# A change to a kernel

A Trainium2 kernel in Tile. Each change is traced through the code before it is run; then its result is given, and at the end why.

## The inputs

From the reference program:

~~~python
kernel_name = 'mk_prb_d1_jaxref_r4_e43d69'
_drawn_inputs = setup_inputs
def setup_inputs(seed: int=0):
    np.random.seed(seed)
    _w = jnp.asarray
    def _L0_attn_setup():
        import jax, jax.numpy as jnp
        import numpy as np
        import math
        D_MODEL = 256
        NUM_HEADS = 16
        D_HEAD = D_MODEL // NUM_HEADS
        N_FREQ = D_HEAD // 2 + 1
        COMPRESSION_RATIO = 0.5
        def _spectral_filter(t, mask):
            tf = jnp.fft.rfft(t, axis=-1)
            tf = tf * mask
            return jnp.fft.irfft(tf, n=t.shape[-1], axis=-1).astype(t.dtype)
        key = jax.random.key(seed)
        k_x, k_qkv, k_out, k_b, k_m = jax.random.split(key, 5)
        B, S = (2, 512)
        x = jax.random.normal(k_x, (B, S, D_MODEL), dtype=jnp.float32)
        w_qkv = jax.random.normal(k_qkv, (D_MODEL, 3 * D_MODEL), dtype=jnp.float32) / math.sqrt(D_MODEL)
        w_out = jax.random.normal(k_out, (D_MODEL, D_MODEL), dtype=jnp.float32) / math.sqrt(D_MODEL)
        b_out = jax.random.normal(k_b, (D_MODEL,), dtype=jnp.float32) * 0.01
        init_logit = math.log(COMPRESSION_RATIO / (1.0 - COMPRESSION_RATIO))
        mask_logits = init_logit + 0.1 * jax.random.normal(k_m, (N_FREQ,), dtype=jnp.float32)
        return {'x': x, 'w_qkv': w_qkv, 'w_out': w_out, 'b_out': b_out, 'mask_logits': mask_logits}
    _L0_attn_in = _L0_attn_setup()
    def _L0_ffn_setup():
        import jax, jax.numpy as jnp
        import numpy as np
        import math
        BETA = 0.9
        THRESHOLD = 1.0
        NUM_STEPS = 5
        ALPHA = 2.0
        @jax.custom_vjp
        def spike_fn(u):
            return (u > 0).astype(u.dtype)
        def _spike_fwd(u):
            return (spike_fn(u), u)
        def _spike_bwd(u, g):
            s = jnp.pi / 2.0 * ALPHA * u
            return (g * (ALPHA / 2.0) / (1.0 + s * s),)
        spike_fn.defvjp(_spike_fwd, _spike_bwd)
        key = jax.random.key(seed)
        k1, k2, k3 = jax.random.split(key, 3)
        n_embd = 256
        x = jax.random.normal(k1, (4, 512, n_embd), dtype=jnp.float32)
        W_fc = jax.random.normal(k2, (4 * n_embd, n_embd), dtype=jnp.float32) / math.sqrt(n_embd)
        W_proj = jax.random.normal(k3, (n_embd, 4 * n_embd), dtype=jnp.float32) / math.sqrt(4 * n_embd)
        return {'x': x, 'W_fc': W_fc, 'W_proj': W_proj}
    _L0_ffn_in = _L0_ffn_setup()
    _d = {'L0_attn_x': _L0_attn_in['x'], 'L0_attn_w_qkv': _L0_attn_in['w_qkv'], 'L0_attn_w_out': _L0_attn_in['w_out'], 'L0_attn_b_out': _L0_attn_in['b_out'], 'L0_attn_mask_logits': _L0_attn_in['mask_logits'], 'L0_ffn_W_fc': _L0_ffn_in['W_fc'], 'L0_ffn_W_proj': _L0_ffn_in['W_proj']}
    _x0 = _d['L0_attn_x']
    _d['L0_attn_x'] = jax.random.normal(jax.random.fold_in(jax.random.key(seed), 1), (2, 2048, 256), dtype=_x0.dtype)
    del _x0
    return _d
def setup_inputs(seed=0):
    import zlib
    import numpy as np
    out = dict(_drawn_inputs(seed))
    spreads = {}
    factors = {'L0_attn_b_out': 7.009, 'L0_attn_mask_logits': 35.705}
    for name, (base, spread) in spreads.items():
        noise = np.random.default_rng([zlib.crc32(name.encode()), seed]).standard_normal(out[name].shape)
        drawn = base * np.exp(spread * noise) if base else spread * noise
        out[name] = jnp.asarray(drawn.astype(out[name].dtype))
    for name, factor in factors.items():
        out[name] = (out[name] * factor).astype(out[name].dtype)
    return out
~~~

## The kernel

This version passes the check below.

~~~python
from contextlib import ExitStack
import concourse.bass as bass
import concourse.tile as tile
from concourse import mybir
from concourse.bass import ds
from concourse.masks import make_identity
from concourse._compat import with_exitstack
F32 = mybir.dt.float32
F32R = mybir.dt.float32r
BF16 = mybir.dt.bfloat16
I32 = mybir.dt.int32
AF = mybir.ActivationFunctionType
ALU = mybir.AluOpType
AX = mybir.AxisListType
PSUM = bass.MemoryType.PSUM
DRAM = bass.MemoryType.DRAM
P = 128
B, S, D = 2, 2048, 256
H, DH = 16, 16
FF = 4 * D
NBLK = B * S // 512
NFP = FF // 256
VW = H * 17 + 15
EPS = 1e-5
HALF_UP = 65 / 128
MLIMIT_BITS = 0x42000000
@with_exitstack
def tile_spectral_attention_spiking_ffn(
    ctx: ExitStack,
    tc: tile.TileContext,
    x: bass.AP,
    wqk_t: bass.AP,
    wv: bass.AP,
    w_out: bass.AP,
    b_out: bass.AP,
    logits: bass.AP,
    wfc_t: bass.AP,
    wpr_t: bass.AP,
    dft: bass.AP,
    pick: bass.AP,
    blk: bass.AP,
    out: bass.AP,
):
    nc = tc.nc
    V, A, G, T, SP = nc.vector, nc.scalar, nc.gpsimd, nc.tensor, nc.sync
    ORDERED = {T.engine, A.engine, V.engine, G.engine, SP.engine}
    def f(t):
        return t.bitcast(F32)
    const = ctx.enter_context(tc.tile_pool(name="const", bufs=1))
    dram = ctx.enter_context(tc.tile_pool(name="dram", bufs=1, space=DRAM))
    ps2 = ctx.enter_context(tc.tile_pool(name="ps2", bufs=3, space=PSUM))
    ps1 = ctx.enter_context(tc.tile_pool(name="ps1", bufs=1, space=PSUM))
    def psum2():
        return ps2.tile([P, 2, 512], F32, tag="ps2", name="ps2")
    def psum1(tag):
        return ps1.tile([P, 512], F32, tag=tag, name=tag)
    qkd = [dram.tile([2, 4 * P, S], F32, tag=f"qkd{b}", name=f"qkd{b}") for b in range(B)]
    mhl = [dram.tile([H, 2, S], F32, tag=f"mhl{b}", name=f"mhl{b}") for b in range(B)]
    xtd = dram.tile([D, S], F32, tag="xtd", name="xtd")
    resd = dram.tile([B * S, D], F32, tag="resd", name="resd")
    atd = [[dram.tile([H, DH + 1, 1024], F32, tag=f"atd{b}{h}", name=f"atd{b}{h}") for h in range(2)]
           for b in range(B)]
    ident = const.tile([P, P], F32, tag="ident", name="ident")
    make_identity(nc, ident)
    vaug = [const.tile([P, S // P, VW], F32, tag=f"vaug{b}", name=f"vaug{b}") for b in range(B)]
    bias_o = const.tile([P, D], F32, tag="bias_o", name="bias_o")
    wo_h = const.tile([P, 2, D], F32R, tag="wo_h", name="wo_h")
    wo_l = const.tile([P, 2, D], F32R, tag="wo_l", name="wo_l")
    wfc_h = const.tile([P, 2, FF], F32R, tag="wfc_h", name="wfc_h")
    wfc_l = const.tile([P, 2, FF], F32R, tag="wfc_l", name="wfc_l")
    wpr_h = const.tile([P, 8, D], F32R, tag="wpr_h", name="wpr_h")
    wpr_l = const.tile([P, 8, D], F32R, tag="wpr_l", name="wpr_l")
    wl_h = const.tile([32, D], F32R, tag="wl_h", name="wl_h")
    wl_l = const.tile([32, D], F32R, tag="wl_l", name="wl_l")
    wqk_h = const.tile([P, 2, 512], F32R, tag="wqk_h", name="wqk_h")
    wqk_l = const.tile([P, 2, 512], F32R, tag="wqk_l", name="wqk_l")
    wv_h = const.tile([P, 2, D], F32R, tag="wv_h", name="wv_h")
    wv_l = const.tile([P, 2, D], F32R, tag="wv_l", name="wv_l")
    bk = const.tile([P, 64], BF16, tag="bk", name="bk")
    nm = [const.tile([64, 8], F32, tag=f"nm{b}", name=f"nm{b}") for b in range(B)]
    off = [const.tile([64, 4], F32, tag=f"off{b}", name=f"off{b}") for b in range(B)]
    qst = [const.tile([P, 1024], F32R, tag=f"qst{i}", name=f"qst{i}") for i in range(2)]
    kst = [const.tile([P, S], F32R, tag=f"kst{i}", name=f"kst{i}") for i in range(2)]
    wide = ctx.enter_context(tc.tile_pool(name="wide", bufs=6))
    def wide_tile(name):
        return wide.tile([P, 1024], F32, tag="wide", name=name)
    wa = tc.alloc_tile_pool(name="wa", bufs=1)
    wk = tc.alloc_tile_pool(name="wk", bufs=2)
    def load_x(n):
        t = wide_tile("x").rearrange("p (t d) -> p t d", d=D)
        SP.dma_start(t[:], x[n * 512:(n + 1) * 512, :].rearrange("(t p) d -> p t d", p=P))
        return t
    ordered = tc.manual_schedule(engines=ORDERED)
    ordered.__enter__()
    NA = NBLK // 2
    xs = {0: wide_tile("x").rearrange("p (t d) -> p t d", d=D)}
    for t in range(2):
        SP.dma_start(xs[0][:, 2 * t:2 * t + 2, :],
                     x[t * 256:(t + 1) * 256, :].rearrange("(t p) d -> p t d", p=P))
    lg = wa.tile([9, 1], F32, tag="lg", name="lg")
    A.dma_start(lg[:], logits[:])
    pk = wa.tile([9, P], F32, tag="pk", name="pk")
    A.dma_start(pk[:], pick[:])
    gd = wa.tile([P, P], F32, tag="gd", name="gd")
    A.dma_start(gd[:], dft[:])
    wraw = wa.tile([P, 4, D], F32, tag="wraw", name="wraw")
    SP.dma_start(wraw[:], wqk_t.rearrange("(m p) d -> p m d", p=P))
    wvr = wa.tile([P, 2, D], F32, tag="wvr", name="wvr")
    SP.dma_start(wvr[:], wv.rearrange("(c p) n -> p c n", p=P))
    xs[1] = load_x(1)
    bkf = wa.tile([P, 64], F32, tag="bkf", name="bkf")
    A.dma_start(bkf[:], blk[:])
    for n in range(2, NA):
        xs[n] = load_x(n)
    NB = S // 256
    xs[NB] = const.tile([P, 2, D], F32, tag="xnb", name="xnb")
    SP.dma_start(xs[NB][:], x[NB * 256:(NB + 1) * 256, :].rearrange("(t p) d -> p t d", p=P))
    MAGIC = 0x5F3759DF
    def moments(pool, tiles):
        nt = len(tiles)
        st = pool.tile([P, 10, 6], F32, tag="st", name="st")
        mv = pool.tile([P, 10, 2], F32, tag="mv", name="mv")
        sm = pool.tile([P, 4, 10], F32, tag="sm", name="sm")
        steps = []
        for t, xt in enumerate(tiles):
            steps.append(lambda t=t, xt=xt: (V.bn_stats(st[:, t, :], xt),
                                             V.bn_aggr(mv[:, t, :], st[:, t, :])))
        var, rt, t1, nmean = (sm[:, i, 0:nt] for i in range(4))
        def guess():
            V.tensor_scalar(var, mv[:, 0:nt, 1], EPS, None, ALU.add)
            V.tensor_scalar(nmean, mv[:, 0:nt, 0], -1.0, None, ALU.mult)
            V.tensor_scalar(rt.bitcast(I32), var.bitcast(I32), -0.5, float(MAGIC), ALU.mult, ALU.add)
        def refine():
            for _ in range(3):
                V.scalar_tensor_tensor(t1, rt, -0.5, rt, ALU.mult, ALU.mult)
                V.tensor_tensor(t1, t1, var, ALU.mult)
                V.scalar_tensor_tensor(rt, t1, 1.5, rt, ALU.add, ALU.mult)
        def apply(eng=G):
            for t, xt in enumerate(tiles):
                eng.tensor_scalar(xt, xt, nmean[:, t:t + 1], rt[:, t:t + 1], ALU.add, ALU.mult)
        return steps, [guess, refine], apply
    def rows(t):
        return [t[:, i, :] for i in range(t.shape[1])]
    def run(steps):
        for step in steps:
            step()
    xn = xs
    stats, solve0, apply0 = moments(wk, rows(xn[0]))
    run(stats)
    A.activation(lg[:], lg[:], AF.Exp, scale=-1.0)
    V.tensor_scalar(lg[:], lg[:], 1.0, None, ALU.add)
    V.reciprocal(lg[:], lg[:])
    pm = psum1("acc")
    T.matmul(pm[:, 0:1], pk[:], lg[:], start=True, stop=True)
    mg = wa.tile([P, P], F32, tag="mg", name="mg")
    mk = wa.tile([P, 1], F32, tag="mk", name="mk")
    V.tensor_copy(mk[:], pm[:, 0:1])
    V.tensor_scalar(mg[:], gd[:], mk[:], None, ALU.mult)
    pm = psum1("misc")
    T.matmul(pm[:, :P], gd[:], mg[:], start=True, stop=True)
    cf = wa.tile([P, P], F32, tag="cf", name="cf")
    A.copy(cf[:], pm[:, :P])
    run(solve0)
    apply0(V)
    stats, solve1, apply1 = moments(wk, rows(xn[1]))
    run(stats)
    def transpose_x(n, xt):
        pt = psum2()
        for c in range(2):
            for t in range(4):
                T.transpose(pt[:, c, t * P:(t + 1) * P], xt[:, t, c * P:(c + 1) * P], ident[:])
        xh = wk.tile([P, 2, 512], F32R, tag="xh", name="xh")
        xl = wk.tile([P, 2, 512], F32R, tag="xl", name="xl")
        A.copy(xh[:], pt[:])
        V.tensor_tensor(xl[:], pt[:], f(xh[:]), ALU.subtract)
        return xh, xl
    def join(n, xh, xl):
        if n < NA - 2:
            xf = wk.tile([P, 1024], F32, tag="xf", name="xf", bufs=1)
        else:
            xf = wide_tile("xf")
        v = xf.rearrange("p (c t) -> p c t", c=2)
        G.tensor_tensor(v, f(xh[:]), f(xl[:]), ALU.add)
        return v
    def store_x(n, v, eng):
        eng.dma_start(xtd[:, n * 512:(n + 1) * 512].rearrange("(c p) t -> p c t", p=P), v)
    tops = {}
    def qk(n, o, xh, xl, sq, between=None):
        b, blkn = n // 4, n % 4
        pq = psum2()
        for i in range(2):
            m = 2 * o + i
            k = 0
            for c in range(2):
                for w, r in ((wqk_h, xh), (wqk_l, xh), (wqk_h, xl)):
                    T.matmul(pq[:, i, :], w[:, c, m * P:(m + 1) * P], r[:, c, :],
                             start=(k == 0), stop=(k == 5))
                    k += 1
        if between is not None:
            between()
        hi = wk.tile([P, 2, 512], F32R, tag="qh", name="qh")
        lo = wk.tile([P, 2, 512], F32R, tag="ql", name="ql")
        A.activation(sq[:, 2 * o:2 * o + 2, :], pq[:], AF.Square)
        A.copy(hi[:], pq[:])
        V.tensor_tensor(lo[:], pq[:], f(hi[:]), ALU.subtract)
        for part, src in enumerate((hi, lo)):
            SP.dma_start(
                qkd[b][part, o * 256:(o + 1) * 256, blkn * 512:(blkn + 1) * 512].rearrange(
                    "(m p) t -> p m t", p=P), f(src[:]))
    def square_sums(b, n, os, pn, sq):
        for o in os:
            for m in range(2):
                T.matmul(pn[o * 32:(o + 1) * 32, :], bk[:, m * 32:(m + 1) * 32], sq[:, 2 * o + m, :],
                         start=(m == 0), stop=(m == 1))
        rows = slice(os[0] * 32, (os[-1] + 1) * 32)
        V.tensor_reduce(nm[b][rows, n:n + 1], pn[rows, :], AX.X, ALU.max)
    def norms(n, sq):
        pn = psum1("acc")
        square_sums(0, n, (0,) if n == NA - 1 else (0, 1), pn, sq)
        hl = wk.tile([H, 512], F32R, tag="hl", name="hl")
        A.copy(hl[:], pn[0:H, :])
        SP.dma_start(mhl[0][:, 0, n * 512:(n + 1) * 512], f(hl[:]))
    def largest(b, o, n):
        rows = slice(o * 32, (o + 1) * 32)
        V.tensor_reduce(off[b][rows, 0:1], nm[b][rows, 0:n], AX.X, ALU.max)
        pt = psum1("misc")
        T.transpose(pt[0:1, 0:32], off[b][rows, 0:1], ident[rows, rows])
        V.tensor_reduce(off[b][0:1, 1 + o:2 + o], pt[0:1, 0:32], AX.X, ALU.max)
    def key_row(b):
        gt = wide_tile("gt")[0:1, :]
        V.tensor_copy(gt.bitcast(F32R), off[b][0:1, 2:3].to_broadcast([1, 1024]))
        return gt
    def both(b):
        V.tensor_tensor(off[b][0:1, 3:4], off[b][0:1, 1:2], off[b][0:1, 2:3], ALU.add)
    def store_top(b, gt, eng=SP):
        for hf in range(2):
            eng.dma_start(mhl[b][:, 1, hf * 1024:(hf + 1) * 1024].unsqueeze(0),
                          gt.unsqueeze(1).to_broadcast([1, H, 1024]))
    def vproj(n, xh, xl):
        b, blkn = n // 4, n % 4
        pv = psum2()
        for t in range(4):
            k = 0
            for c in range(2):
                for w, r in ((wv_h, xh), (wv_l, xh), (wv_h, xl)):
                    T.matmul(pv[:, t // 2, (t % 2) * D:(t % 2 + 1) * D],
                             r[:, c, t * P:(t + 1) * P], w[:, c, :],
                             start=(k == 0 and t % 2 == 0), stop=(k == 5 and t % 2 == 1),
                             skip_group_check=True)
                    k += 1
            if t == 1:
                yield
        va = vaug[b][:, blkn * 4:(blkn + 1) * 4, :H * 17].rearrange(
            "p t (h d) -> p t h d", d=17)[:, :, :, :DH]
        A.copy(va, pv.rearrange("p a (t h d) -> p (a t) h d", t=2, d=DH))
    groups = [(b, hf, pr) for b in range(B) for hf in range(2) for pr in range(H // 2)]
    def load_offsets(gi, eng=SP):
        b, hf, pr = groups[gi]
        for i in range(2):
            eng.dma_start(f(qst[gi % 2][i * 64 + 48:i * 64 + 50, :]),
                          mhl[b][2 * pr + i, :, hf * 1024:(hf + 1) * 1024])
    def stack_queries(dst, src, eng):
        for part, o, n in ((0, 0, 2), (1, 2 * DH, 1)):
            v = src(part).unsqueeze(0)
            eng.dma_start(f(dst[o:o + n * DH, :]), v.to_broadcast([n] + list(v.shape[1:])) if n > 1 else src(part))
    def stack_keys(dst, src, eng):
        eng.dma_start(f(dst[0:2 * DH, :]), src(slice(0, 2)))
        eng.dma_start(f(dst[2 * DH:3 * DH, :]), src(0))
    def load_queries(gi, eng):
        b, hf, pr = groups[gi]
        for i in range(2):
            r = (2 * pr + i) * DH
            stack_queries(qst[gi % 2][i * 64:(i + 1) * 64, :],
                          lambda part: qkd[b][part, r:r + DH, hf * 1024:(hf + 1) * 1024], eng)
    def load_keys(gi, eng, cols=slice(0, S)):
        b, hf, pr = groups[gi]
        for i in range(2):
            r = 256 + (2 * pr + i) * DH
            stack_keys(kst[gi % 2][i * 64:(i + 1) * 64, cols],
                       lambda part: qkd[b][part, r:r + DH, cols], eng)
    for b in range(B):
        G.memset(vaug[b][:, :, H * 17:], 1.0)
        G.memset(vaug[b][:, :, :H * 17].rearrange("p t (h d) -> p t h d", d=17)[:, :, :, DH], 1.0)
    for i in range(2):
        G.memset(f(qst[i][:]), 0.0)
        G.memset(f(kst[i][:]), -1.0)
    pw = psum2()
    for c in range(2):
        for m in range(4):
            T.matmul(pw[:, c, m * P:(m + 1) * P], wraw[:, m, c * P:(c + 1) * P], cf[:],
                     start=(m == 0), stop=(m == 3), skip_group_check=True)
    A.copy(wqk_h[:], pw[:])
    V.tensor_tensor(wqk_l[:], pw[:], f(wqk_h[:]), ALU.subtract)
    xt = transpose_x(0, xn.pop(0))
    A.copy(wv_h[:], wvr[:])
    G.tensor_tensor(wv_l[:], wvr[:], f(wv_h[:]), ALU.subtract)
    V.tensor_copy(bk[:], bkf[:])
    run(solve1)
    apply1()
    sqs, xhl, xfs = {}, {}, {}
    late = []
    def all_keys():
        square_sums(0, NA - 1, (1,), psum1("acc"), sqs[NA - 1])
        late.append(vproj(NA - 2, *xhl[NA - 2]))
        next(late[0])
        largest(0, 1, NA)
        late.append(key_row(0))
        for i in range(2):
            SP.dma_start(f(qst[0][i * 64 + 49:i * 64 + 50, :]), late[1])
    for n in range(NA):
        xhl[n] = xt
        xh, xl = xt
        sqs[n] = wk.tile([P, 4, 512], BF16, tag="sq", name="sq")
        qk(n, 1, xh, xl, sqs[n])
        if n > 0:
            norms(n - 1, sqs.pop(n - 1))
        if n + 1 < NA:
            xt = transpose_x(n + 1, xn.pop(n + 1))
        if n < 2:
            stats, solve, apply = moments(wk, rows(xn[n + 2]))
            run(stats)
        qk(n, 0, xh, xl, sqs[n], all_keys if n == NA - 1 else None)
        if n < 2:
            run(solve)
            apply()
        if n == 1:
            load_queries(0, SP)
            load_keys(0, SP, slice(0, 1024))
        if n == 2:
            for i in range(2):
                SP.dma_start(f(qst[0][i * 64 + 48:i * 64 + 49, :]), mhl[0][i:i + 1, 0, 0:1024])
        if n < NA - 2:
            list(vproj(n, xh, xl))
        xfs[n] = join(n, xh, xl)
        if n < NA - 2:
            store_x(n, xfs.pop(n), G)
    next(late[0], None)
    norms(NA - 1, sqs.pop(NA - 1))
    last = vproj(NA - 1, *xhl[NA - 1])
    next(last)
    largest(0, 0, NA)
    both(0)
    store_top(0, late[1])
    next(last, None)
    ordered.__exit__(None, None, None)
    top = nc.values_load(off[0][0:1, 3:4].bitcast(I32))
    wk.release()
    wa.release()
    def exact_maxima(b):
        first = b * len(groups) // B
        q, k = qst[(first + 1) % 2], kst[(first + 1) % 2]
        with tc.tile_pool(name="gp", bufs=1) as gp:
            mx = gp.tile([P, S // P, 2], F32, tag="mx", name="mx")
            mm = gp.tile([P, S // P], F32, tag="mm", name="mm")
            mmh = gp.tile([P, S // P], F32R, tag="mmh", name="mmh")
            mml = gp.tile([P, S // P], F32R, tag="mml", name="mml")
            V.memset(f(q[32:64, :]), 0.0)
            with tc.For_i(0, H, 1) as h:
                stack_keys(k, lambda part: qkd[b][part, ds(h * DH + 256, DH), :], G)
                for hf in range(2):
                    stack_queries(q, lambda part: qkd[b][part, ds(h * DH, DH), hf * 1024:(hf + 1) * 1024], G)
                    for t in range(8):
                        for c in range(2):
                            pp = psum2()
                            for i in range(2):
                                kc = (2 * c + i) * 512
                                T.matmul(pp[:, i, :], q[0:64, t * P:(t + 1) * P], k[0:64, kc:kc + 512],
                                         start=True, stop=True)
                            V.tensor_reduce(mx[:, hf * 8 + t, c:c + 1], pp[:], AX.XY, ALU.max)
                V.tensor_reduce(mm[:], mx[:], AX.X, ALU.max)
                V.tensor_copy(mmh[:], mm[:])
                V.tensor_tensor(mml[:], mm[:], f(mmh[:]), ALU.subtract)
                for c, src in enumerate((mmh, mml)):
                    with nc.allow_non_contiguous_dma(reason="row maxima"):
                        G.dma_start(mhl[b][ds(h, 1), c, :].rearrange("o (t p) -> p (o t)", p=P),
                                     f(src[:]))
        load_offsets(first, G)
    with tc.If(top > MLIMIT_BITS):
        exact_maxima(0)
    wb = ctx.enter_context(tc.tile_pool(name="wb", bufs=2))
    ordered = tc.manual_schedule(engines=ORDERED)
    ordered.__enter__()
    prob, acc = {}, {}
    dve = []
    def scores(k, j):
        gi, c = divmod(k, S // P)
        sc = psum2()
        for i in range(2):
            r = slice(i * 64, (i + 1) * 64)
            T.matmul(sc[:, i, :], kst[gi % 2][r, c * P:(c + 1) * P],
                     qst[gi % 2][r, j * 512:(j + 1) * 512], start=True, stop=True)
        p = wide_tile("prob").rearrange("p (i t) -> p i t", i=2)
        A.activation(p, sc[:], AF.Exp)
        prob[k, j] = p
    def values(k):
        gi, c = divmod(k, S // P)
        b, hf, pr = groups[gi]
        if c == 0:
            acc[gi] = psum1("acc")
        for j in range(2):
            p = prob.pop((k, j))
            for i in range(2):
                ct = 2 * j + i
                h = 2 * pr + i
                T.matmul(acc[gi][ct * 32:(ct + 1) * 32, :], vaug[b][:, c, h * 17:h * 17 + 32],
                         p[:, i, :], start=(c == 0), stop=(c == S // P - 1))
        if c == S // P - 1 and gi + 1 < len(groups):
            o = wb.tile([P, 512], F32, tag="o", name="o", bufs=1)
            V.tensor_copy(o[:], acc.pop(gi)[:])
            for ct in range(4):
                j, i = divmod(ct, 2)
                SP.dma_start(atd[b][hf][2 * pr + i, :, j * 512:(j + 1) * 512],
                             o[ct * 32:ct * 32 + DH + 1, :])
            done.add(gi)
    done, stored = set(), set()
    def spikes(s, y):
        xx = wb.tile([P, 2, D], F32, tag="xx", name="xx", bufs=1)
        SP.dma_start(xx[:], x[s * 256:(s + 1) * 256, :].rearrange("(t p) d -> p t d", p=P))
        xv = xx.rearrange("p t d -> p (t d)")
        n = wb.tile([P, 512], F32, tag="n", name="n", bufs=1)
        st = {"mem": y}
        def first():
            V.tensor_scalar(n[:], y[:], 1.0, None, ALU.is_gt)
        def charge():
            st["u"] = wb.tile([P, 512], F32, tag="u", name="u", bufs=1)
            V.scalar_tensor_tensor(st["u"][:], st["mem"][:], 0.9, y[:], ALU.mult, ALU.add)
        def reset():
            nm = wb.tile([P, 512], F32, tag="mem", name="mem")
            V.scalar_tensor_tensor(nm[:], st["mem"][:], 1.0, st["u"][:], ALU.is_gt, ALU.subtract,
                                   reverse1=True)
            st["mem"] = nm
        def count():
            V.scalar_tensor_tensor(n[:], st["mem"][:], 1.0, n[:], ALU.is_gt, ALU.add)
        def last():
            V.scalar_tensor_tensor(xv, n[:], 0.2, xv, ALU.mult, ALU.add)
        def store():
            V.tensor_tensor(xx[:], xx[:], bias_o.unsqueeze(1).to_broadcast([P, 2, D]), ALU.add)
            SP.dma_start(resd[s * 256:(s + 1) * 256, :].rearrange("(t p) d -> p t d", p=P), xx[:])
            stored.add(s)
        return [first] + [charge, reset, count] * 4 + [last, store]
    def load_xt(s):
        t = wb.tile([P, 2, 256], F32, tag="xt", name="xt")
        SP.dma_start(t[:], xtd[:, s * 256:(s + 1) * 256].rearrange("(c p) t -> p c t", p=P))
        return t
    def split(t):
        xh = wb.tile([P, 2, 256], F32R, tag="xh", name="xh", bufs=1)
        xl = wb.tile([P, 2, 256], F32R, tag="xl", name="xl", bufs=1)
        G.tensor_scalar(xh[:], t[:], 1.0, 0.0, ALU.mult, ALU.add)
        G.tensor_tensor(xl[:], t[:], f(xh[:]), ALU.subtract)
        return xh, xl
    def load_rows(s):
        t = wb.tile([P, 2, 256], F32, tag="xt", name="xt")
        SP.dma_start(t[:], x[s * 256:(s + 1) * 256, :].rearrange("(t p) d -> p t d", p=P))
        normalize_rows(s, t, 2)
        return t
    def normalize_rows(s, t, wait):
        steps, solve, apply = moments(wb, rows(t))
        dve.extend([lambda: None] * wait + steps + solve + [apply, lambda: normal.add(s)])
    xtn, normal = {NB: xn.pop(NB)}, set()
    normalize_rows(NB, xtn[NB], 0)
    def fetch(s):
        if s is not None:
            xtn[s] = load_rows(s) if s >= NB else load_xt(s)
    def project(w_h, w_l, o, xh, xl, bank):
        for i in range(2):
            k = 0
            fo = (2 * o + i) * P
            for c in range(2):
                for w, r in ((w_h, xh), (w_l, xh), (w_h, xl)):
                    T.matmul(bank[:, i * 256:(i + 1) * 256], w[:, c, fo:fo + P], r[:, c, :],
                             start=(k == 0 and i == 0), stop=(k == 5 and i == 1),
                             skip_group_check=True)
                    k += 1
                if c == 0 or i == 0:
                    yield 3, False
    def qkv(s):
        while s not in normal:
            yield 0, True
        raw = xtn.pop(s)
        n = s - NB
        tk = slice(n * 256, (n + 1) * 256)
        pt = psum1("misc")
        for c in range(2):
            for t in range(2):
                T.transpose(pt[:, (2 * c + t) * P:(2 * c + t + 1) * P], raw[:, t, c * P:(c + 1) * P],
                            ident[:])
        xh = wb.tile([P, 2, 256], F32R, tag="xh", name="xh", bufs=1)
        xl = wb.tile([P, 2, 256], F32R, tag="xl", name="xl", bufs=1)
        V.tensor_copy(xh.rearrange("p a b -> p (a b)"), pt[:])
        V.tensor_tensor(xl.rearrange("p a b -> p (a b)"), pt[:], f(xh.rearrange("p a b -> p (a b)")),
                        ALU.subtract)
        yield 4, True
        sq = wb.tile([P, 4, 256], BF16, tag="sq", name="sq", bufs=1)
        for o in range(2):
            pq = psum1("misc")
            yield from project(wqk_h, wqk_l, o, xh, xl, pq)
            hi = wb.tile([P, 2, 256], F32R, tag="qh", name="qh")
            lo = wb.tile([P, 2, 256], F32R, tag="ql", name="ql")
            V.tensor_copy(hi.rearrange("p a b -> p (a b)"), pq[:])
            V.tensor_tensor(lo.rearrange("p a b -> p (a b)"), pq[:],
                            f(hi.rearrange("p a b -> p (a b)")), ALU.subtract)
            G.tensor_tensor(sq[:, 2 * o:2 * o + 2, :], f(hi[:]), f(hi[:]), ALU.mult)
            for part, src in enumerate((hi, lo)):
                SP.dma_start(qkd[1][part, o * 256:(o + 1) * 256, tk].rearrange("(m p) t -> p m t", p=P),
                             f(src[:]))
            yield 3, True
        pv = psum1("misc")
        for t in range(2):
            k = 0
            for c in range(2):
                for w, r in ((wv_h, xh), (wv_l, xh), (wv_h, xl)):
                    T.matmul(pv[:, t * D:(t + 1) * D], r[:, c, t * P:(t + 1) * P], w[:, c, :],
                             start=(k == 0 and t == 0), stop=(k == 5 and t == 1),
                             skip_group_check=True)
                    k += 1
                if c == 0 or t == 0:
                    yield 3, False
        va = vaug[1][:, 2 * n:2 * n + 2, :H * 17].rearrange("p t (h d) -> p t h d", d=17)[:, :, :, :DH]
        V.tensor_copy(va, pv.rearrange("p (t h d) -> p t h d", t=2, d=DH))
        yield 3, True
        pn = psum1("misc")
        square_sums(1, n, (0, 1), pn[:, 0:256], sq)
        hl = wb.tile([H, 256], F32R, tag="hl", name="hl", bufs=1)
        V.tensor_copy(hl[:], pn[0:H, 0:256])
        SP.dma_start(mhl[1][:, 0, tk], f(hl[:]))
        yield 2, True
        xtn[s] = (xh, xl)
    def all_offsets():
        for o in range(2):
            largest(1, o, NB)
            yield 1, True
        both(1)
        store_top(1, key_row(1))
        yield 1, True
    def feed_forward(s, nxt):
        if s < NB:
            xtn[s] = split(xtn[s])
        xh, xl = xtn.pop(s)
        fetch(nxt)
        hs = []
        late = None
        for fp in range(NFP):
            ph = psum1("misc")
            yield from project(wfc_h, wfc_l, fp, xh, xl, ph)
            h = wb.tile([P, 512], F32, tag="h", name="h")
            hh = wb.tile([P, 2, 256], F32R, tag=f"hh{fp}", name="hh", bufs=1)
            hl = wb.tile([P, 2, 256], F32R, tag=f"hl{fp}", name="hl", bufs=1)
            V.tensor_scalar(h[:], ph[:], 0.0, None, ALU.max)
            if late is not None:
                late()
            G.tensor_tensor(h[:], h[:], h[:], ALU.mult)
            G.tensor_scalar(hh.rearrange("p a b -> p (a b)"), h[:], 1.0, 0.0, ALU.mult, ALU.add)
            def late(h=h, hh=hh, hl=hl):
                V.tensor_tensor(hl.rearrange("p a b -> p (a b)"), h[:],
                                f(hh.rearrange("p a b -> p (a b)")), ALU.subtract)
            hs.append((hh, hl))
            yield 3, True
        yield from slot()
        yp = psum1("misc")
        for fo in range(8):
            hh, hl = hs[fo // 2]
            for t in range(2):
                for k, (h, w) in enumerate(((hh, wpr_h), (hh, wpr_l), (hl, wpr_h))):
                    T.matmul(yp[:, t * D:(t + 1) * D], h[:, fo % 2, t * P:(t + 1) * P], w[:, fo, :],
                             start=(fo == 0 and k == 0 and t == 0),
                             stop=(fo == 7 and k == 2 and t == 1), skip_group_check=True)
                if fo < 7 or t == 0:
                    yield 3, False
            if fo == 0:
                late()
        y = wb.tile([P, 512], F32, tag="y", name="y", bufs=1)
        V.tensor_copy(y[:], yp[:])
        dve.extend(spikes(s, y))
        yield 3, True
    def load_weights():
        pieces = [(wfc_t[c * P:(c + 1) * P, j * 512:(j + 1) * 512], wfc_h[:, c, j * 512:(j + 1) * 512],
                   wfc_l[:, c, j * 512:(j + 1) * 512], None) for j in range(2) for c in range(2)]
        pieces += [(wpr_t[j * 256:(j + 1) * 256, :], wpr_h[:, 2 * j:2 * j + 2, :],
                    wpr_l[:, 2 * j:2 * j + 2, :], 2) for j in range(4)]
        pieces += [(w_out, wo_h[:], wo_l[:], 2)]
        pieces += [(w_out[D - 32:, :], wl_h[:], wl_l[:], 0)]
        raws = {}
        def start(j):
            if j == len(pieces):
                SP.dma_start(bias_o[:], b_out.partition_broadcast(P))
            if j >= len(pieces):
                return
            src, hi, lo, nf = pieces[j]
            if j < 8:
                raw = wb.tile([P, 2, 256], F32R, tag=f"h{'hl'[j % 2]}{j // 2}", name="wraw", bufs=1)
                raw = f(raw.rearrange("p a b -> p (a b)"))
            else:
                raw = wb.tile([P, 512], F32, tag="h", name="wraw")[:]
            if nf is None:
                pass
            elif nf:
                raw = raw.rearrange("p (c n) -> p c n", c=nf)
                src = src.rearrange("(c p) n -> p c n", p=P)
            else:
                raw = raw[0:32, :D]
            SP.dma_start(raw, src)
            G.tensor_scalar(hi, raw, 1.0, 0.0, ALU.mult, ALU.add)
            raws[j] = raw
        def finish(j):
            src, hi, lo, nf = pieces[j]
            V.tensor_tensor(lo, raws.pop(j), f(hi), ALU.subtract)
            if j == 1:
                for i in range(8, 11):
                    start(i)
        for i in range(8):
            start(i)
        dve.extend([lambda: None] + [lambda j=j: finish(j) for j in range(len(pieces))])
    LAST = (B - 1, 1)
    def load_attention(b, hf, q, at, sm, rs):
        nh = 8 if (b, hf) != LAST else 6
        if nh < 8:
            V.memset(at[nh * DH:, 1, :], 0.0)
            V.memset(sm[nh * DH:, 1, :], 1.0)
        tk = slice(q * 256, (q + 1) * 256)
        for c, n in ((0, 8), (1, nh)):
            src = atd[b][hf][c * 8:c * 8 + n, :, tk]
            SP.dma_start(at[:n * DH, c, :], src[:, 0:DH, :])
            SP.dma_start(sm[:n * DH, c, :], src[:, DH:DH + 1, :].to_broadcast([n, DH, 256]))
        row = b * S + hf * 1024 + q * 256
        SP.dma_start(rs[:], resd[row:row + 256, :].rearrange("(t p) d -> p t d", p=P))
    def normalize(at, sm, ah, al):
        return [
            lambda: V.reciprocal(sm[:], sm[:]),
            lambda: V.tensor_tensor(at[:], at[:], sm[:], ALU.mult),
            lambda: V.tensor_copy(ah, at[:]),
            lambda: V.tensor_tensor(al, at[:], f(ah), ALU.subtract),
        ]
    fin = {}
    def out_proj(b, hf, q, ah, al, rs, po):
        for t in range(2):
            k = 0
            for c in range(2):
                for a, w in ((ah, wo_h), (ah, wo_l), (al, wo_h)):
                    T.matmul(po[:, t * D:(t + 1) * D], a[:, c, t * P:(t + 1) * P], w[:, c, :],
                             start=(k == 0 and t == 0), stop=(k == 5 and t == 1),
                             skip_group_check=True)
                    k += 1
                if t == 0 or c == 0:
                    yield 3, False
        rv = rs.rearrange("p t d -> p (t d)")
        V.tensor_tensor(rv, po, rv, ALU.add)
        if (b, hf) == LAST:
            fin[q] = rs
        else:
            row = b * S + hf * 1024 + q * 256
            SP.dma_start(out[row:row + 256, :].rearrange("(t p) d -> p t d", p=P), rs[:])
        yield 3, True
    outs = [(b, hf, q) for b in range(B) for hf in range(2) for q in range(4) if (b, hf) != LAST]
    coming, ready = [], []
    def prepare():
        if not outs or coming or ready:
            return
        b, hf, q = outs[0]
        if groups.index((b, hf, H // 2 - 1)) not in done or (b * 2 + hf) * 4 + q not in stored:
            return
        at = wb.tile([P, 2, 256], F32, tag="at", name="at", bufs=1)
        sm = wb.tile([P, 2, 256], F32, tag="smb", name="sm", bufs=1)
        rs = wb.tile([P, 2, D], F32, tag="rs", name="rs")
        ahl = wb.tile([P, 2, 2, 256], F32R, tag="ahl", name="ahl", bufs=1)
        ah, al = ahl[:, 0], ahl[:, 1]
        load_attention(*outs.pop(0), at, sm, rs)
        item = (b, hf, q, ah, al, rs)
        coming.append(item)
        def arrive():
            coming.remove(item)
            ready.append(item)
        dve[:0] = [lambda: None] * 3 + normalize(at, sm, ah, al) + [arrive]
    def slot():
        if ready:
            yield from out_proj(*ready.pop(0), psum1("misc")[:])
        prepare()
    def side():
        order = list(range(NB, 2 * NB)) + list(range(NB))
        load_weights()
        for n, s in enumerate(order):
            if s >= NB:
                yield from qkv(s)
            yield from feed_forward(s, order[n + 1] if n + 1 < len(order) else None)
            yield from slot()
            if s == 2 * NB - 1:
                yield from all_offsets()
                reached.add("offsets")
        while outs or coming or ready:
            yield from slot()
            yield 0, True
        while dve or len(groups) - 2 not in done:
            yield 0, True
        parts = []
        for q in range(4):
            at = wb.tile([P, 2, 256], F32, tag=f"hh{q}", name="at", bufs=1)
            sm = wb.tile([P, 2, 256], F32, tag=f"hl{q}", name="sm", bufs=1)
            rs = wb.tile([P, 2, D], F32, tag="rs" if q < 2 else "xt", name="fin")
            load_attention(*LAST, q, at, sm, rs)
            parts.append((at, sm, rs))
        for _ in range(2):
            yield 0, True
        for q, (at, sm, rs) in enumerate(parts):
            ah = wb.tile([P, 2, 256], F32R, tag="qh", name="ah")
            al = wb.tile([P, 2, 256], F32R, tag="ql", name="al")
            for n, step in enumerate(normalize(at, sm, ah[:], al[:])):
                step()
                if n % 2:
                    yield 0, True
            yield from out_proj(*LAST, q, ah, al, rs, psum1("misc")[:])
        reached.add("end")
    LAG = 2
    NPAIR = len(groups) * (S // P)
    reached = set()
    HALF = NPAIR // 2
    stream = side()
    credit = 0.0
    for k in range(NPAIR + LAG):
        gi, c = divmod(k, S // P)
        if k < NPAIR:
            if k == HALF:
                assert "offsets" in reached
                ordered.__exit__(None, None, None)
                top = nc.values_load(off[1][0:1, 3:4].bitcast(I32))
                with tc.If(top > MLIMIT_BITS):
                    exact_maxima(1)
                ordered = tc.manual_schedule(engines=ORDERED)
                ordered.__enter__()
            for j in range(2):
                scores(k, j)
            if k == 0:
                while len(dve) > 1:
                    dve.pop(0)()
                dve[:0] = [lambda: None] * 3
                load_keys(0, SP, slice(1024, S))
                for n in (NA - 2, NA - 1):
                    store_x(n, xfs.pop(n), SP)
            if c == (4 if gi == 0 else 0) and gi + 1 < len(groups):
                assert groups[gi + 1][0] == 0 or "offsets" in reached
                load_queries(gi + 1, SP)
                load_keys(gi + 1, SP)
                load_offsets(gi + 1)
            credit += 5.0 if k < HALF - 16 else 4.0
            while credit > 0 and stream is not None:
                step = next(stream, None)
                if step is None:
                    stream = None
                    break
                credit -= step[0]
                if step[1]:
                    break
        if k >= LAG:
            values(k - LAG)
        for _ in range(1 if 16 <= k < NPAIR - 40 else 2):
            if dve:
                dve.pop(0)()
    while stream is not None and next(stream, None) is not None:
        if dve:
            dve.pop(0)()
    o = wb.tile([P, 512], F32, tag="o", name="o", bufs=1)
    pa = acc.pop(len(groups) - 1)
    tps, ans, pts = [], [], []
    for ch in range(2):
        V.tensor_copy(o[:, ch * 256:(ch + 1) * 256], pa[:, ch * 256:(ch + 1) * 256])
        tps.append(psum2())
        for t in range(2):
            T.transpose(tps[ch][:, 0, t * P:(t + 1) * P], o[:, (2 * ch + t) * P:(2 * ch + t + 1) * P],
                        ident[:])
    for ch in range(2):
        tv = tps[ch][:, 0, :256].rearrange("p (t j i d) -> p t j i d", t=2, j=2, i=2)
        r = wb.tile([P, 2, 2, 2], F32, tag="r", name="r")
        V.reciprocal(r[:], tv[:, :, :, :, DH])
        an = wb.tile([P, 2, 2, 2, DH], F32, tag="an", name="an")
        for j in range(2):
            V.tensor_tensor(an[:, j], tv[:, :, j, :, :DH],
                            r[:, :, j, :].unsqueeze(3).to_broadcast([P, 2, 2, DH]), ALU.mult)
        for j in range(2):
            for t in range(2):
                T.transpose(tps[ch][0:32, 1, (2 * j + t) * P:(2 * j + t + 1) * P],
                            an[:, j, t].rearrange("p i d -> p (i d)"), ident[:])
    lhl = []
    for ch in range(2):
        lh = wb.tile([P, 2, 256], F32R, tag="xh" if ch else "y", name="lh", bufs=1)
        ll = wb.tile([P, 2, 256], F32R, tag="xl" if ch else "xx", name="ll", bufs=1)
        lh, ll = (t.rearrange("p a b -> p (a b)")[0:32] for t in (lh, ll))
        A.copy(lh, tps[ch][0:32, 1, :])
        V.tensor_tensor(ll, tps[ch][0:32, 1, :], f(lh), ALU.subtract)
        lhl.append((lh, ll))
    for ch in range(2):
        lh, ll = lhl[ch]
        po = psum2()
        for j in range(2):
            for t in range(2):
                sl = slice((2 * j + t) * P, (2 * j + t + 1) * P)
                for k, (a, w) in enumerate(((lh, wl_h), (lh, wl_l), (ll, wl_h))):
                    T.matmul(po[:, j, t * D:(t + 1) * D], a[:, sl], w[:],
                             start=(k == 0 and t == 0), stop=(k == 2 and t == 1), skip_group_check=True)
            y = fin[2 * j + ch]
            yv = y.rearrange("p t d -> p (t d)")
            V.tensor_tensor(yv, po[:, j, :], yv, ALU.add)
            row = (B - 1) * S + 1024 + (2 * j + ch) * 256
            SP.dma_start(out[row:row + 256, :].rearrange("(t p) d -> p t d", p=P), y[:])
    ordered.__exit__(None, None, None)
def _constants():
    import numpy as np
    n = np.arange(DH)
    rows, freq = [], []
    for k in range(DH // 2 + 1):
        edge = k in (0, DH // 2)
        rows.append(np.cos(2 * np.pi * k * n / DH) * np.sqrt((1 if edge else 2) / DH))
        freq.append(k)
        if not edge:
            rows.append(np.sin(2 * np.pi * k * n / DH) * np.sqrt(2 / DH))
            freq.append(k)
    dft = np.kron(np.eye(P // DH), np.array(rows)).astype(np.float32)
    pick = np.zeros((DH // 2 + 1, P), np.float32)
    pick[np.tile(freq, P // DH), np.arange(P)] = 0.5
    blk = np.zeros((P, 64), np.float32)
    for i in range(2):
        blk[np.arange(P), i * 40 + np.arange(P) // DH] = HALF_UP
    return dft, pick, blk
def kernel(L0_attn_x, L0_attn_w_qkv, L0_attn_w_out, L0_attn_b_out, L0_attn_mask_logits,
           L0_ffn_W_fc, L0_ffn_W_proj):
    import numpy as np
    import concourse.bacc as bacc
    from concourse.bass_utils import run_bass_kernel_spmd
    dft, pick, blk = _constants()
    c = np.ascontiguousarray
    wqkv = np.asarray(L0_attn_w_qkv)
    arrays = {
        "x": c(np.asarray(L0_attn_x).reshape(B * S, D)),
        "wqk_t": c(wqkv[:, :2 * D].T),
        "wv": c(wqkv[:, 2 * D:]),
        "w_out": c(np.asarray(L0_attn_w_out)),
        "b_out": c(np.asarray(L0_attn_b_out)),
        "logits": c(np.asarray(L0_attn_mask_logits).reshape(DH // 2 + 1, 1)),
        "wfc_t": c(np.asarray(L0_ffn_W_fc).T),
        "wpr_t": c(np.asarray(L0_ffn_W_proj).T),
        "dft": dft,
        "pick": pick,
        "blk": blk,
    }
    nc = bacc.Bacc("TRN2", target_bir_lowering=False, num_devices=1)
    args = [nc.dram_tensor(n, a.shape, F32, kind="ExternalInput").ap() for n, a in arrays.items()]
    args.append(nc.dram_tensor("out", (B * S, D), F32, kind="ExternalOutput").ap())
    with tile.TileContext(nc) as tc:
        tile_spectral_attention_spiking_ffn(tc, *args)
    r = run_bass_kernel_spmd(nc, [arrays], core_ids=[0])
    return r.results[0]["out"].reshape(B, S, D)
~~~

## The check

Each version is built for the chip and then run in the instruction-level simulator with its race detector on. The run must end, and the outputs must be finite and agree with the reference within bounds. A version can fail by a data race, a semaphore race, a deadlock, NaN or inf, wrong values, a read of memory that it has not written, or a refusal by the build. The simulator fills memory that was never written with NaN and refuses most reads of bytes that still belong to an earlier tile. Tile gives a tile its slot at its first write; tiles of one tag take their slots in the order in which the code first writes them, while other ready work may be reordered; a deadlock over slots is found when the kernel is built.

## Change 1, to the kernel above

~~~diff
--- before.py
+++ after.py
@@ -611,18 +611,24 @@
             start(i)
         dve.extend([lambda: None] + [lambda j=j: finish(j) for j in range(len(pieces))])
     LAST = (B - 1, 1)
-    def load_attention(b, hf, q, at, sm, rs):
-        nh = 8 if (b, hf) != LAST else 6
-        if nh < 8:
-            V.memset(at[nh * DH:, 1, :], 0.0)
-            V.memset(sm[nh * DH:, 1, :], 1.0)
-        tk = slice(q * 256, (q + 1) * 256)
-        for c, n in ((0, 8), (1, nh)):
-            src = atd[b][hf][c * 8:c * 8 + n, :, tk]
-            SP.dma_start(at[:n * DH, c, :], src[:, 0:DH, :])
-            SP.dma_start(sm[:n * DH, c, :], src[:, DH:DH + 1, :].to_broadcast([n, DH, 256]))
-        row = b * S + hf * 1024 + q * 256
-        SP.dma_start(rs[:], resd[row:row + 256, :].rearrange("(t p) d -> p t d", p=P))
+    fin = {}
+    def first_row(b, hf, q):
+        return b * S + hf * 1024 + q * 256
+    def by_tile(t):
+        return t.rearrange("(t p) d -> p t d", p=P)
+    def load_pieces(pieces, at, sm):
+        for j, (b, hf, q, h0, n) in enumerate(pieces):
+            if n < 8:
+                V.memset(at[n * DH:, j, :], 0.0)
+                V.memset(sm[n * DH:, j, :], 1.0)
+            src = atd[b][hf][h0:h0 + n, :, q * 256:(q + 1) * 256]
+            SP.dma_start(at[:n * DH, j, :], src[:, 0:DH, :])
+            SP.dma_start(sm[:n * DH, j, :], src[:, DH:DH + 1, :].to_broadcast([n, DH, 256]))
+    def load_rest(b, hf, q, tag):
+        rs = wb.tile([P, 2, D], F32, tag=tag, name="rs")
+        row = first_row(b, hf, q)
+        SP.dma_start(rs[:], by_tile(resd[row:row + 256, :]))
+        return rs
     def normalize(at, sm, ah, al):
         return [
             lambda: V.reciprocal(sm[:], sm[:]),
@@ -630,41 +636,63 @@
             lambda: V.tensor_copy(ah, at[:]),
             lambda: V.tensor_tensor(al, at[:], f(ah), ALU.subtract),
         ]
-    fin = {}
-    def out_proj(b, hf, q, ah, al, rs, po):
+    def project_out(po, ah, al, pieces):
         for t in range(2):
-            k = 0
-            for c in range(2):
+            k, last = 0, 3 * len(pieces) - 1
+            for j, c in pieces:
                 for a, w in ((ah, wo_h), (ah, wo_l), (al, wo_h)):
-                    T.matmul(po[:, t * D:(t + 1) * D], a[:, c, t * P:(t + 1) * P], w[:, c, :],
-                             start=(k == 0 and t == 0), stop=(k == 5 and t == 1),
+                    T.matmul(po[:, t * D:(t + 1) * D], a[:, j, t * P:(t + 1) * P], w[:, c, :],
+                             start=(k == 0 and t == 0), stop=(k == last and t == 1),
                              skip_group_check=True)
                     k += 1
-                if t == 0 or c == 0:
+                if t == 0 or k <= last:
                     yield 3, False
+    def add_out(rs, po):
         rv = rs.rearrange("p t d -> p (t d)")
         V.tensor_tensor(rv, po, rv, ALU.add)
-        if (b, hf) == LAST:
-            fin[q] = rs
-        else:
-            row = b * S + hf * 1024 + q * 256
-            SP.dma_start(out[row:row + 256, :].rearrange("(t p) d -> p t d", p=P), rs[:])
+    def out_whole(b, hf, q, rs, ah, al):
+        po = psum1("misc")
+        yield from project_out(po, ah, al, ((0, 0), (1, 1)))
+        add_out(rs, po[:])
+        row = first_row(b, hf, q)
+        SP.dma_start(by_tile(out[row:row + 256, :]), rs[:])
         yield 3, True
+    def out_part(r, c, ah, al):
+        for j in range(2):
+            po = psum1("misc")
+            yield from project_out(po, ah, al, ((j, c),))
+            add_out(fin[2 * r + j], po[:])
+            yield 3, True
     outs = [(b, hf, q) for b in range(B) for hf in range(2) for q in range(4) if (b, hf) != LAST]
+    outs += [(r, 0) for r in range(2)]
     coming, ready = [], []
+    def complete(key):
+        if len(key) == 3:
+            b, hf, q = key
+            return groups.index((b, hf, H // 2 - 1)) in done and first_row(b, hf, q) // 256 in stored
+        r = key[0]
+        return groups.index(LAST + (3,)) in done and all(
+            first_row(*LAST, q) // 256 in stored for q in (2 * r, 2 * r + 1))
     def prepare():
-        if not outs or coming or ready:
+        if coming or ready:
             return
-        b, hf, q = outs[0]
-        if groups.index((b, hf, H // 2 - 1)) not in done or (b * 2 + hf) * 4 + q not in stored:
+        key = next((o for o in outs if complete(o)), None)
+        if key is None:
             return
+        outs.remove(key)
         at = wb.tile([P, 2, 256], F32, tag="at", name="at", bufs=1)
         sm = wb.tile([P, 2, 256], F32, tag="smb", name="sm", bufs=1)
-        rs = wb.tile([P, 2, D], F32, tag="rs", name="rs")
         ahl = wb.tile([P, 2, 2, 256], F32R, tag="ahl", name="ahl", bufs=1)
         ah, al = ahl[:, 0], ahl[:, 1]
-        load_attention(*outs.pop(0), at, sm, rs)
-        item = (b, hf, q, ah, al, rs)
+        if len(key) == 3:
+            load_pieces([key + (0, 8), key + (8, 8)], at, sm)
+            item = out_whole(*key, load_rest(*key, "rs"), ah, al)
+        else:
+            qs = (2 * key[0], 2 * key[0] + 1)
+            load_pieces([LAST + (q, 0, 8) for q in qs], at, sm)
+            for q in qs:
+                fin[q] = load_rest(*LAST, q, "qh" if q < 2 else "ql")
+            item = out_part(*key, ah, al)
         coming.append(item)
         def arrive():
             coming.remove(item)
@@ -672,7 +700,7 @@
         dve[:0] = [lambda: None] * 3 + normalize(at, sm, ah, al) + [arrive]
     def slot():
         if ready:
-            yield from out_proj(*ready.pop(0), psum1("misc")[:])
+            yield from ready.pop(0)
         prepare()
     def side():
         order = list(range(NB, 2 * NB)) + list(range(NB))
@@ -690,23 +718,18 @@
             yield 0, True
         while dve or len(groups) - 2 not in done:
             yield 0, True
-        parts = []
-        for q in range(4):
-            at = wb.tile([P, 2, 256], F32, tag=f"hh{q}", name="at", bufs=1)
-            sm = wb.tile([P, 2, 256], F32, tag=f"hl{q}", name="sm", bufs=1)
-            rs = wb.tile([P, 2, D], F32, tag="rs" if q < 2 else "xt", name="fin")
-            load_attention(*LAST, q, at, sm, rs)
-            parts.append((at, sm, rs))
-        for _ in range(2):
-            yield 0, True
-        for q, (at, sm, rs) in enumerate(parts):
-            ah = wb.tile([P, 2, 256], F32R, tag="qh", name="ah")
-            al = wb.tile([P, 2, 256], F32R, tag="ql", name="al")
-            for n, step in enumerate(normalize(at, sm, ah[:], al[:])):
-                step()
-                if n % 2:
-                    yield 0, True
-            yield from out_proj(*LAST, q, ah, al, rs, psum1("misc")[:])
+        for r in range(2):
+            at, sm, ah, al = (wb.tile([P, 2, 256], F32R if n > 1 else F32, tag=f"h{'hl'[n % 2]}{2 * r + n // 2}",
+                                      name="part", bufs=1) for n in range(4))
+            load_pieces([LAST + (q, 8, 6) for q in (2 * r, 2 * r + 1)], at, sm)
+            dve.extend(([lambda: None] * 3 if r == 0 else []) + normalize(at, sm, ah[:], al[:]) +
+                       [lambda r=r: reached.add(r)])
+            coming.append((r, ah, al))
+        while coming:
+            r, ah, al = coming.pop(0)
+            while r not in reached:
+                yield 0, True
+            yield from out_part(r, 1, ah, al)
         reached.add("end")
     LAG = 2
     NPAIR = len(groups) * (S // P)
@@ -739,7 +762,7 @@
                 load_queries(gi + 1, SP)
                 load_keys(gi + 1, SP)
                 load_offsets(gi + 1)
-            credit += 5.0 if k < HALF - 16 else 4.0
+            credit += 4.8 if k < HALF - 16 else 4.2
             while credit > 0 and stream is not None:
                 step = next(stream, None)
                 if step is None:
@@ -750,7 +773,7 @@
                     break
         if k >= LAG:
             values(k - LAG)
-        for _ in range(1 if 16 <= k < NPAIR - 40 else 2):
+        for _ in range(1 if 16 <= k < NPAIR - 40 and len(dve) < 12 else 2):
             if dve:
                 dve.pop(0)()
     while stream is not None and next(stream, None) is not None:
~~~

### Trace

1. The diff in order.
   - `load_attention` becomes `load_pieces` (tiles `at`, `sm`; DRAM `atd`) and `load_rest` (DRAM `resd` into a tag given by the caller).
   - `out_proj` is split into `project_out`, `add_out`, `out_whole` and `out_part`, on PSUM tag `misc`.
   - `outs` gains `(0, 0)` and `(1, 0)`, and `complete` tests both kinds of key. `prepare` takes any complete key and builds a generator. `fin` moves to tags `qh`/`ql`.
   - `slot` runs the stored generator.
   - The tail of `side` uses tags `hh0..3`/`hl0..3` for `at, sm, ah, al`, covers only heads 8 to 13, and runs its steps through `dve`.
   - The credit goes from 5.0/4.0 to 4.8/4.2.
   - `dve` drains two per trip when it holds 12 or more.

2. Does the slower credit break `assert groups[gi + 1][0] == 0 or "offsets" in reached`? It first bites at k=240 (gi=15, c=0), before that trip's credit.
   - `qkv`: 4, then two times (9+3), then 9+3, then 2, which is 42.
   - `feed_forward`: 4*(9+3)=48, then 15 yields of 3 plus 3 = 48, so 96.
   - `slot` costs nothing here, since no key is complete.
   - Eight rounds cost 8*138=1104, and `all_offsets` adds 3.
   - The last `feed_forward` step needs 4.8*(k+1) > 1101, which is k=229. The three offset yields each end a trip: 230, 231, 232. At k=233 `reached.add("offsets")` runs. The assert at 240 has about six trips of margin.

3. Can `while s not in normal` eat that margin? Unused credit carries over.
   - At the start `dve` is three blanks and the `normal.add`, popped two per trip, so the wait ends at k=1.
   - Later, `load_rows` appends 8 entries at the start of a `feed_forward` of 20 trips. The preceding `spikes` left 15 entries, less about 9 popped during `qkv`, so about 14 are ahead. They clear in time, and the new drain rule only speeds this up.

4. At k=256 the ordered schedule closes and the `If` is emitted. Total credit is 1152+16*4.2=1219, so the stream is about 16 units into `feed_forward(1)`, inside a `project` with an open `misc` group. `exact_maxima(1)` uses `psum2`, pool `gp`, `qst[1]` and `kst[1]`. Bank `misc` is untouched, so its partial sum and bits survive. `qst[1]` is reloaded for group 17 only after the block in code order.

5. Keys. `complete((b, hf, q))` compares `first_row // 256` = 8b+4hf+q, the old index. For `(r, 0)` it needs group index 16+8+3=27 done and rows 12+2r, 13+2r stored. Heads 0 to 7 of `atd[1][1]` come from groups 24 to 27, each written before `done.add`. Those rows were stored in the first half. Could an early pick read unfinished `wo_l`? The earliest whole key needs `stored` of s=0, long after `finish(8)` popped within the first ten trips.

6. Lazy generators: `out_whole(*key, load_rest(*key, "rs"), ah, al)` evaluates the load at once, while `psum1("misc")` is called only when `slot` enters the body. `slot` exhausts the generator before `prepare` runs, so the single slots `at`, `smb` and `ahl` have all their earlier readers in program order before the next writes. `arrive` sits behind the four normalize steps, so `ah`/`al` are written before the matmuls are emitted.

7. `fin` in `qh` and `ql`, two slots each: fin[0], fin[1] in `qh`; fin[2], fin[3] in `ql`. They live to the end. Does any later tile take those tags? `qkv` is their other user in `wb`, and its last trip is before k=240. The loads come after group 27, k about 449. The old tail's use of `qh`/`ql` is deleted. Each tag gets exactly two long-lived tiles, so no slot wait is left open. Sizes are equal, [P,2,256] of 4 bytes.

8. `project_out` with one piece: last=2. At t=0, k=0 has `start`, clearing the bank. At t=1 the first matmul has no start and its columns have clear bits, so it overwrites, the rule the Trainium skill's PSUM page states; the rest accumulate. `stop` falls at k=2, t=1. With two pieces last=5, and the old flags and yields return. `out_part` takes `ah[:, j]` with weight rows c, and adds into `fin[2r+j]`. Between j=0 and j=1 the `misc` slot is freed by the Vector add that Tile tracks.

9. Coverage of the last quarter: part c=0 gives heads 0 to 7. The tail's `load_pieces` with (q, 8, 6) gives heads 8 to 13 in partitions 0 to 95, and sets 96 to 127 to 0 in `at` and 1 in `sm` for each j. Their quotient is 0, finite. Heads 14, 15 are added by `wl_h`/`wl_l` at the end. Each head counts once, and `resd` is loaded once per q.

10. Tail tags: n=0..3 gives `hh{2r}`, `hl{2r}`, `hh{2r+1}`, `hl{2r+1}`, so r=0 takes 0 and 1 and r=1 takes 2 and 3. No tag is used twice. Their former owners belong to the last `feed_forward`, already emitted. `ah` and `al` are F32R, written by a Vector copy and subtract, as the matmul with `wo_h` needs. Group 30 (heads 12, 13) is `done` before these loads, by `len(groups) - 2 not in done`.

11. Does the tail stop? `dve` is empty at entry; 8+5 entries are appended, and each trip or final-loop step pops at least one, so `reached` gets 0 and 1. Those markers follow the normalize steps, so the matmuls are emitted after the writes to `ah`. `coming` holds triples here, and no `slot` call follows to misread them. If the stream runs past the 514 trips, the final `while` finishes it before `fin` is read.

12. Do new picks in `outs` stall? Every key's conditions become true without depending on the others: `done` grows with `values`, `stored` with `dve`. The normalize steps put in front of `spikes` need only loads already queued on SP, whose sources were written earlier. No cycle forms.

13. Weighing: no fault was met. The riskiest new access is the early, long-lived `fin` tile in `qh`/`ql`, closed by `groups.index(LAST + (3,)) in done`, which puts it after every `qkv`. The tightest count is the k=240 assert, met at k=233. The forecast is that the version passes.

Verdict before the run: it passes the check (chance of passing: 88 in 100).

### Result

The version passed the check.

## Why change 1 passed

A near version deadlocked:

~~~text
DeadlockException: Deadlock detected!
Tile y_10446 (needed by I-10447, InstTensorCopy from kernel.py::572) is waiting for a slot of tag 'y' (without tag= or offset=, a tile's tag is its name) of pool 'wb' (bufs=1); all of that tag's slots are held by y_9867.
Tile misc_10467 (needed by I-10468, InstMatmult from kernel.py::644) is waiting for a slot of tag 'misc' (without tag= or offset=, a tile's tag is its name) of pool 'ps1' (bufs=1); all of that tag's slots are held by misc_10232.
[cut]
~~~

From that version to this one:

~~~diff
--- before.py
+++ after.py
@@ -774,5 +774,5 @@
         if k >= LAG:
             values(k - LAG)
-        for _ in range(1 if 16 <= k < NPAIR - 40 else 2):
+        for _ in range(1 if 16 <= k < NPAIR - 40 and len(dve) < 12 else 2):
             if dve:
                 dve.pop(0)()
~~~

The place that the message names first is the single slot of tag `y` (`bufs=1`). `spikes(s, y)` leaves its readers in the `dve` list. The last reader of `y` is the fourth `charge`, 11th of 15 entries. If `V.tensor_copy(y[:], yp[:])` of the next `feed_forward` is issued first, it waits for a slot whose release needs Vector steps issued behind it.

The change raises the load. `complete(o)` lets any finished key be taken, and each pick puts 3+4+1=8 entries in front of the waiting spikes. A block with two picks queues 15+16=31 entries. Its credit is 96+2*12=120, or about 29 trips at 4.2, so one pop per trip falls behind.

The message fits. `y_10446`, needed by an `InstTensorCopy`, waits on `y_9867`. `misc_10467` waits on `misc_10232`, likely the `yp` bank that the blocked copy should empty. `len(dve) < 12` makes the loop pop two once 12 entries wait; only that line differs, and the build then succeeds. The deciding rule comes from the message, the slot rule of the check and the kernel's `manual_schedule`: where that fixes the issue order on one engine, the order must not put a `bufs=1` tile's last readers behind the first write of the next tile of that tag. No program was built for the near version, so its chip run is not run.

The trace in hindsight. The forecast was right. No step decided the real risk. Step 12 asked whether picks stall and closed on `done`, `stored` and the loads, without counting `dve` entries against the one slot of `y`. Step 3 met the new drain rule only as a speed-up. Recounted: 42 and 96 credits, 1104, k=229 and 233, 1219, group 27, k=449, 8+5 entries. The result settles the assert margin in step 2 and the slot use of `qh`/`ql` in step 7. No step rested on left-out lines.

To carry over. When a change queues more deferred steps or puts them in front of a list under `manual_schedule`, count entries added and popped per round, and check that every deferred reader of a `bufs=1` tile is issued before the next tile of that tag is written on the same ordered engine.
